# A change to a kernel

A Trainium2 kernel in raw Bass. Each change is traced through the code before it is run; then its result is given, and at the end why.

## The inputs

From the reference program:

~~~python
kernel_name = 'mk_xattn_ffn_d2_seqx_r4_d4caa7'
~~~

The reference program's inputs, by name, type and shape:

~~~text
x: float32 [32, 112, 256]
ctx_1024: float32 [32, 375, 256]
L0_xattn_Wk: float32 [256, 256]
L0_xattn_Wv: float32 [256, 256]
L0_xattn_bv: float32 [256]
L0_xattn_Wq: float32 [256, 256]
L0_xattn_bq: float32 [256]
L0_xattn_Wo: float32 [256, 256]
L0_xattn_bo: float32 [256]
L0_ffn_gate_kernel: float32 [256, 16]
L0_ffn_gate_bias: float32 [16]
L0_ffn_w_gate: float32 [16, 256, 128]
L0_ffn_w_up: float32 [16, 256, 128]
L0_ffn_w_down: float32 [16, 128, 256]
L0_ffn_sw_gate: float32 [256, 256]
L0_ffn_sw_up: float32 [256, 256]
L0_ffn_sw_down: float32 [256, 256]
L1_xattn_Wq: float32 [256, 256]
L1_xattn_bq: float32 [256]
L1_xattn_Wk: float32 [256, 256]
L1_xattn_bk: float32 [256]
L1_xattn_Wv: float32 [256, 256]
L1_xattn_bv: float32 [256]
L1_xattn_Wo: float32 [256, 256]
L1_xattn_bo: float32 [256]
L1_ffn_ew: float32 [6, 3]
L1_ffn_act_w: float32 [6]
L1_ffn_We: float32 [20, 256, 256]
L1_ffn_be: float32 [20, 256]
L1_ffn_Wq: float32 [6, 256, 256]
L1_ffn_Wk: float32 [6, 256, 256]
L1_ffn_Wv: float32 [6, 256, 256]
L1_ffn_Wo: float32 [6, 256, 256]
L1_ffn_ln_g: float32 [256]
L1_ffn_ln_b: float32 [256]
~~~

## The kernel

This version passes the check below. Parts that the changes do not touch are left out, as marked.

~~~python
from contextlib import ExitStack
import concourse.bass as bass
import numpy as np
from concourse import mybir
ALU = mybir.AluOpType
ACT = mybir.ActivationFunctionType
AX = mybir.AxisListType.X
F32 = mybir.dt.float32
BF16 = mybir.dt.bfloat16
I32 = mybir.dt.int32
P = 128
B, S, D = 32, 112, 256
SC = 375
NT, CT = 3, 125
NB = 4
T = NB * S
G = B // NB
DC = D // P
E, M = 16, 128
NG, GE = 4, 4
XH, XD = 16, 16
NODES, PREV = 6, 5
FH, FD = 8, 32
STRIPS = 4
L0_EPS, DAG_EPS = 1e-5, 1e-6
MASKED = -1e30
DAG = []
_at = 0
for _c in range(NODES):
    _n = min(_c + 1, PREV)
    DAG.append(((_c - 1, _at + _n - 1), (_c - _n, _at), (_c - _n + _n // 2, _at + _n // 2)))
    _at += _n
# ... lines 33 to 38 stand in the diff
SETS, _n = [], 0
for _w in range(WINDOWS):
    SETS.append([(_n + i, *s) for i, s in enumerate(window_sets(_w))])
    _n += len(SETS[-1])
def lag(w):
# ... lines 44 to 59 stand in the diff
    with ExitStack() as ctx:
        def sb(name, shape, dt=F32):
            return ctx.enter_context(nc.sbuf_tensor(name, shape, dt))
        def sem(name):
            return ctx.enter_context(nc.semaphore(name))
        bank = [ctx.enter_context(nc.psum_tensor(f"bank{i}", [P, 512], F32)) for i in range(8)]
        x2_dram = nc.dram_tensor("x2_scratch", [B * S, D], F32, kind="Internal").ap()
        x_wq, x_wk, x_wv, x_wo = (sb(f"x_w{n}", [P, DC, D]) for n in "qkvo")
        f_edge = sb("f_edge", [P, NODES, DC, D])
        f_wq = sb("f_wq", [P, NODES, DC, D])
        f_kk = sb("f_kk", [P, NODES, DC, D])
        f_vv = sb("f_vv", [P, NODES, DC, D])
        f_wo = sb("f_wo", [P, NODES, DC, D])
        ident = sb("ident", [P, P])
        causal = sb("causal", [S, S])
# ... lines 75 to 78 left out
        bo1 = sb("bo1", [S, D])
        ln_g = sb("ln_g", [S, D])
        ln_b = sb("ln_b", [S, D])
        half_mask = sb("half_mask", [P, 2])
        bq0 = sb("bq0", [P, DC])
        raw_bq0, raw_bv0 = sb("raw_bq0", [P, DC]), sb("raw_bv0", [P, DC])
        bq1, bk1, bv1 = sb("bq1", [P, DC]), sb("bk1", [P, DC]), sb("bv1", [P, DC])
        bq1_half = sb("bq1_half", [P, 2, DC])
        ewc = sb("ewc", [P, NODES, 3])
        actw = sb("actw", [P, NODES])
        be_in = sb("be_in", [P, 3, NODES, DC])
        be_q = sb("be_q", [P, NODES, DC])
        be_kv = sb("be_kv", [P, 2, NODES, DC])
# ... lines 92 to 94 left out
        def cut(*shape):
            n = int(np.prod(shape))
            v = arena[:, at[0]:at[0] + n]
            at[0] += n
            assert at[0] <= ARENA, at[0]
            names = "abcd"[:len(shape)]
            if len(shape) == 1:
                return v
            return v.rearrange(f"p ({' '.join(names)}) -> p {' '.join(names)}", **dict(zip(names, shape)))
# ... lines 104 to 114 left out
        xg, xn, x1, xb = cut(NB, D), cut(NB, D), cut(NB, D), cut(NB, D)
# ... lines 116 to 134 left out
        yg, x3 = cut(NB, D), cut(NB, D)
        cT = cut(DC, T)
        node = [cut(DC, T) for _ in range(NODES + 1)]
        keys = cut(DC, NB, STRIPS, S)
        qhT = cut(2, DC, T)
        aT = cut(DC, T)
        vx = cut(2, NB, D)
        vv = cut(NB, D)
        SLOTS = 3
# ... lines 144 to 150 stand in the diff
        mv = sb("mv", [S, NB, 2])
        rs_v, rs_y, rs_t = sb("rs_v", [S, NB]), sb("rs_y", [S, NB]), sb("rs_t", [S, NB])
        RING = 8
        nmax, nbias = sb("nmax", [S, RING, NB]), sb("nbias", [S, RING, NB])
        rsum, rinv = sb("rsum", [S, RING, NB]), sb("rinv", [S, RING, NB])
        setup_loaded = sem("setup_loaded")
        fused = sem("fused")
        fused_copied = sem("fused_copied")
        loaded = sem("loaded")
        inputs_used = sem("inputs_used")
        vec = sem("vec")
        norm_ready = sem("norm_ready")
        turned = sem("turned")
        xnT_ready = sem("xnT_ready")
        q_ps, q_ready = sem("q_ps"), sem("q_ready")
# ... lines 166 to 168 left out
        o_ps, o_ready = sem("o_ps"), sem("o_ready")
        out_ps = sem("out_ps")
        bias_added = sem("bias_added")
        logit_ps, sig_ready = sem("logit_ps"), sem("sig_ready")
        comb_ready, combT_ps, combT_ready = sem("comb_ready"), sem("combT_ps"), sem("combT_ready")
        gu_ps, th_ready = sem("gu_ps"), sem("th_ready")
        h1_done, h2_done = sem("h1_done"), sem("h2_done")
        cb_ps, inter_ready, down_ps = sem("cb_ps"), sem("inter_ready"), sem("down_ps")
        k_ps, k_ready = sem("k_ps"), sem("k_ready")
        v_ps, v_ready = sem("v_ps"), sem("v_ready")
        e_ps, e_ready = sem("e_ps"), sem("e_ready")
        rinv_ready, normed = sem("rinv_ready"), sem("normed")
        x3_ready, node_ready = sem("x3_ready"), sem("node_ready")
# ... lines 182 to 187 stand in the diff
            q_ps, q_ready, s_ps, max_ready, exp_done, t_ps, t_copied, o_ps, o_ready, out_ps,
# ... lines 189 to 213 stand in the diff
                for s in per_iteration:
                    sp.sem_clear(s)
                for s in engines or (go_pe, go_act, go_dve, go_pool):
                    sp.sem_inc(s, 1)
            n = [0]
            def load(dst, src):
                n[0] += 16
                sp.dma_start(dst, src).then_inc(setup_loaded, 16)
# ... lines 222 to 283 left out
            with sp.Fori(0, G - 1) as g:
# ... lines 285 to 287 left out
                sp.wait_ge(loaded, LOADS)
                release()
            store_group(G - 1, x2_dram, xn)
            def load_group2(g):
                sp.dma_start(yg[0:S], x2_dram[bass.ds(g * T, T), :].rearrange("(b s) d -> s b d", s=S)).then_inc(loaded, 16)
                for c in range(DC):
                    sp.dma_start(cT[:, c].rearrange("p (b s) -> p b s", b=NB),
                                 a["ctxT"][c * P:(c + 1) * P, bass.ds(g * NB * SC, NB * SC)].rearrange(
                                     "p (b s) -> p b s", b=NB)[:, :, 0:S]).then_inc(loaded, 16)
            release(go_pool)
            sp.wait_ge(result, 1)
# ... lines 299 to 318 stand in the diff
            pe.wait_ge(setup_loaded, counts["setup"])
            jobs = [(wq0, wk0), (wv0, wo0)] + [(weT[:, i], wkv[:, i]) for i in range(2 * NODES)]
            for i, (lhsT, rhs) in enumerate(jobs):
# ... lines 322 to 346 left out
            def go():
                pe.wait_ge(go_pe, 1)
                pe.sem_clear(go_pe)
            def turn(k):
# ... lines 351 to 370 left out
            with pe.Fori(0, G):
# ... lines 372 to 407 left out
                for k in range(E + 3):
# ... lines 409 to 429 left out
                    if k >= 1:
                        pe.wait_ge(inter_ready, k)
                        for b in range(NB):
                            last = mm(bank[b // 2][0:S, (b % 2) * D:(b % 2 + 1) * D],
                                      inter[:, (k - 1) % 2, b * S:(b + 1) * S], w_down[:, k - 1, :],
# ... lines 435 to 508 stand in the diff
                                                       node[NODES][:, i, h * TH + b * S:h * TH + (b + 1) * S], ident[:, :])
                    last.then_inc(fin_ps, 1)
            def scores(w, n, c, b, par):
                if n >= 3:
                    pe.wait_ge(exp_done, n - 2)
                last = mm(bank[n % 3][0:S, 0:T], qhT[:, par, c, b * S:(b + 1) * S],
                          keys[:, c, b].rearrange("p j s -> p (j s)"), start=True, stop=(w >= 2))
                if w < 2:
                    last = mm(bank[n % 3][0:S, 0:T], ident_h[0:S],
                              causal_h[0:S], start=False, stop=True)
                last.then_inc(s_ps, 1)
# ... lines 520 to 527 left out
            def weigh(w, n, c, b, par):
                pe.wait_ge(t_copied, n + 1)
                for j in range(STRIPS):
                    col = c * P + 32 * j
                    last = mm(bank[6][32 * j:32 * j + 32, c * TH + b % HB * S:c * TH + (b % HB + 1) * S],
# ... lines 533 to 570 stand in the diff
                act.wait_ge(go_act, 1)
                act.sem_clear(go_act)
            def take_turned(k, dst):
                act.wait_ge(turned, k + 1)
                for c in range(DC):
                    nc.scalar.activation(dst[:, c, :], bank[c][:, 0:T], ACT.Identity).then_inc(xnT_ready, 1)
            with act.Fori(0, G):
                go()
                take_turned(0, xnT)
                for o in range(DC):
                    act.wait_ge(q_ps, o + 1)
                    nc.scalar.activation(qT[:, o, :], bank[2 + o][:, 0:T], ACT.Identity,
                                         bias=bq0[:, o:o + 1]).then_inc(q_ready, 1)
                for b in range(NB):
                    act.wait_ge(max_ready, b + 1)
                    nc.scalar.activation(pr0[0:S, b, :], bank[4 + b][0:S, 0:SC], ACT.Exp, bias=nbias[:, 0, b:b + 1],
                                         scale=float(D) ** -0.5, accum_out=rsum[:, 0, b:b + 1]).then_inc(exp_done, 1)
                act.wait_ge(o_ps, NB)
                for c in range(DC):
                    nc.scalar.activation(oT[:, c, :], bank[2 + c][:, 0:T], ACT.Identity).then_inc(o_ready, 1)
                take_turned(1, xnT)
                act.wait_ge(logit_ps, 1)
                nc.scalar.activation(sig[0:S], bank[2][0:S, 0:NB * E].rearrange("p (b e) -> p b e", b=NB),
                                     ACT.Tanh, scale=0.5).then_inc(sig_ready, 1)
                for k in range(E + 2):
                    act.wait_ge(gu_ps, k + 1)
                    if k >= 2:
# ... lines 598 to 620 stand in the diff
                            n = SETS[w][i][0]
                            act.wait_ge(max_ready, n + 1)
                            if n >= SLOTS:
                                act.wait_ge(normed, n - SLOTS + 1)
                            for j in range(STRIPS):
                                last = nc.scalar.activation(
# ... lines 627 to 638 stand in the diff
            chain = [0]
            def link(ins):
                chain[0] += 1
                ins.then_inc(vec, 1)
                dve.wait_ge(vec, chain[0])
# ... lines 644 to 669 stand in the diff
                V.tensor_scalar(bq1_half[:, par, :], bq1[:], half_mask[:, par:par + 1], None, ALU.mult)
            V.tensor_tensor(be_q[:], be_in[:, 0], ewc[:, :, 0:1].to_broadcast([P, NODES, DC]), ALU.mult)
            dsts = [score0[:], value0[:]] + [f_kk[:, i] for i in range(NODES)] + [f_vv[:, i] for i in range(NODES)]
            for i, dst in enumerate(dsts):
                dve.wait_ge(fused, i + 1)
                V.tensor_copy(dst, bank[i % 8][:, :].rearrange("p (c n) -> p c n", c=DC)).then_inc(fused_copied, 1)
# ... lines 676 to 684 left out
            def route():
# ... lines 686 to 715 left out
                link(V.scalar_tensor_tensor(comb[0:S], rank[0:S], 3.5, s64, ALU.is_lt, ALU.mult))
                link(V.tensor_reduce(csum[0:S], comb[0:S], axis=AX, op=ALU.add))
                link(V.tensor_scalar(csum[0:S], csum[0:S], 1e-20, None, ALU.add))
                link(V.reciprocal(csum[0:S], csum[0:S]))
                V.scalar_tensor_tensor(comb[0:S], comb[0:S], 2.5, csum[0:S].unsqueeze(2).to_broadcast([S, NB, E]),
# ... lines 721 to 727 stand in the diff
                    V.tensor_scalar(nbias[:, 0, b:b + 1], nmax[:, 0, b:b + 1], -float(D) ** -0.5, None,
                                    ALU.mult).then_inc(max_ready, 1)
                for b in range(NB):
# ... lines 731 to 735 left out
                link(V.reciprocal(rinv[:, 0, :], rsum[:, 0, :]))
                dve.wait_ge(bias_added, 1)
                for b in range(NB):
                    dve.wait_ge(out_ps, b // 2 + 1)
                    last = V.scalar_tensor_tensor(x1[0:S, b, :], bank[b // 2][0:S, (b % 2) * D:(b % 2 + 1) * D],
# ... lines 741 to 747 stand in the diff
                    dve.wait_ge(th_ready, k + 1)
                    if k >= 2:
                        dve.wait_ge(inter_ready, k - 1)
                    V.scalar_tensor_tensor(h1[:, k % 2, :], th[:, k % 2, :], 1.0, bank[4 + k % 2][:, 0:T],
                                           ALU.add, ALU.mult).then_inc(h1_done, 1)
# ... lines 753 to 758 left out
                    else:
                        V.scalar_tensor_tensor(h2[:, k % 2, :], h1[:, k % 2, :], 0.5, bank[6 + k % 2][:, 0:T],
                                               ALU.mult, ALU.mult).then_inc(h2_done, 1)
                        dve.wait_ge(h2_done, k - 1)
                        dve.wait_ge(cb_ps, k - 1)
                        V.tensor_tensor(inter[:, k % 2, :], h2[:, k % 2, :], bank[2 + k % 2][:, 0:T], ALU.mult).then_inc(inter_ready, 1)
                    if k == 0:
                        dve.wait_ge(combT_ps, 1)
                        V.tensor_copy(combT[0:E, :], bank[3][0:E, 0:T]).then_inc(combT_ready, 1)
                dve.wait_ge(down_ps, E + 2)
# ... lines 769 to 854 stand in the diff
                            V.tensor_reduce(nbias[:, n % RING, :], bank[n % 3][0:S, 0:T].rearrange(
                                "p (j s) -> p j s", j=STRIPS), axis=AX, op=ALU.max, negate=True).then_inc(max_ready, 1)
                        if 1 <= i <= len(SETS[w]):
                            n = SETS[w][i - 1][0]
                            dve.wait_ge(exp_done, n + 1)
                            if n >= RING:
                                dve.wait_ge(normed, n - RING + 1)
                            V.reciprocal(rinv[:, n % RING, :], rsum[:, n % RING, :]).then_inc(rinv_ready, 1)
                        if i == 1 and w:
# ... lines 864 to 886 stand in the diff
                rows_add(xb, xg, bias0, bias_added)
            go()
            nc.gpsimd.memset(keys[:], 0.0)
# ... lines 890 to 900 stand in the diff
                            pool.wait_ge(t_ps, n - SLOTS + 1)
                        nc.gpsimd.tensor_tensor(
                            pn[0:S, n % SLOTS, :].rearrange("p (j s) -> p j s", j=STRIPS),
# ... lines 904 to 912 stand in the diff
    f = {k: np.asarray(v) for k, v in inputs.items()}
    def t(w):
        return np.swapaxes(w, -1, -2)
    def col(b):
        return t(b.reshape(*b.shape[:-1], DC, P))
# ... lines 918 to 944 left out
~~~

## The check

Each version is built for the chip and then run in the instruction-level simulator with its race detector on. The run must end, and the outputs must be finite and agree with the reference within bounds. A version can fail by a data race, a semaphore race, a deadlock, NaN or inf, wrong values, a read of memory that it has not written, or a refusal by the build. The simulator fills memory that was never written with NaN and refuses most reads of bytes that still belong to an earlier tile.

## Change 1, to the kernel above

~~~diff
--- before.py
+++ after.py
@@ -33,6 +33,7 @@
 HB = NB // 2
 TH = HB * S
 WINDOWS = 2 * (NODES + 1)
+LAST = WINDOWS
 def window_sets(w):
     batches = range(w % 2 * HB, w % 2 * HB + HB)
     return [(c, b, par) for c in range(DC) for b in batches for par in range(2 if w < 2 else 1)]
@@ -44,16 +45,20 @@
     return 3 if w < 2 else 2
 def steps(w):
     return len(SETS[w]) + lag(w)
-def pieces(r):
-    if r <= 0:
-        return {6: ["turn"], 8: ["queries"], 9: ["keys"], 10: ["values"]}
-    if r == 1:
-        return {2: ["out"], 7: ["turn"], 8: ["edge", "keys"], 9: ["queries"], 10: ["values"]}
-    if r == 2:
-        return {2: ["out"], 5: ["turn", "edge", "keys", "queries", "values"]}
-    if r < WINDOWS - 1:
-        return {0: ["keys"], 2: ["out"], 3: ["edge"], 4: ["queries"], 5: ["values"]}
-    return {2: ["out"], 4: ["final"]}
+def pieces(w):
+    if w == 0:
+        return {1: [("out", LAST)], 5: [("turn", 0)], 7: [("final", LAST)],
+                8: [("keys", 0), ("queries", 0)], 9: [("values", 0)]}
+    if w == 1:
+        return {2: [("out", 1)], 7: [("turn", 1)], 8: [("edge", 1), ("keys", 1)], 9: [("queries", 1)], 10: [("values", 1)]}
+    if w == 2:
+        return {2: [("out", 2)], 5: [(name, 2) for name in ("turn", "edge", "keys", "queries", "values")]}
+    if w < WINDOWS - 1:
+        return {0: [("keys", w)], 2: [("out", w)], 3: [("edge", w)], 4: [("queries", w)], 5: [("values", w)]}
+    return {0: [("keys", -1)], 2: [("out", w)], 3: [("values", -1)], 4: [("final", w)], 5: [("turn", -1), ("queries", -1)]}
+ORDER = [piece for w in range(WINDOWS) for i in range(len(SETS[w]) + 3) for piece in pieces(w).get(i, [])]
+NODE_OUTS = [r for name, r in ORDER if name == "out" and (r == LAST or r > 2)]
+NORMS = {LAST: 0, 1: HB, 2: 2 * HB, -1: 3 * HB, WINDOWS - 1: 3 * HB + NB}
 def rows(ap):
     return ap.rearrange("(c p) n -> p c n", p=P)
 def build(nc, a, out):
@@ -144,7 +149,7 @@
         pr, pn = cut(SLOTS, STRIPS * S), cut(SLOTS, STRIPS * S)
         pT = cut(SLOTS, STRIPS * S)
         ynT = cut(DC, T)
-        yn = cut(NB, D)
+        yn, yf = cut(NB, D), cut(NB, D)
         ident_h = cut(S // 2).bitcast(BF16)
         causal_h = cut(STRIPS * S // 2).bitcast(BF16)
         stats = sb("stats", [S, NB, 6])
@@ -182,6 +187,8 @@
         fin_ps = sem("fin_ps")
         result = sem("result")
         stored = sem("stored")
+        result_stored = sem("result_stored")
+        yf_free = sem("yf_free")
         go_pe, go_act, go_dve, go_pool = sem("go_pe"), sem("go_act"), sem("go_dve"), sem("go_pool")
         per_iteration = [
             setup_loaded, fused, fused_copied, loaded, inputs_used, vec, norm_ready, turned, xnT_ready,
@@ -189,25 +196,17 @@
             bias_added, logit_ps, sig_ready, comb_ready, combT_ps, combT_ready, gu_ps, th_ready, h1_done,
             h2_done, cb_ps, inter_ready, down_ps, k_ps, k_ready, v_ps, v_ready, e_ps, e_ready,
             rinv_ready, normed, x3_ready, node_ready, fin_ps, result, stored,
+            yf_free,
         ]
         counts = {}
         block = ctx.enter_context(nc.Block())
         PROJECTION_BANKS = (4, 5, 7)
-        order = [(name, r) for r in range(-1, WINDOWS + 1) for names in pieces(r).values() for name in names]
         def projection_bank(name, r):
-            return bank[PROJECTION_BANKS[order.index((name, r)) % 3]]
-        def key_strips(engine, r, bk, strips):
-            h, c = 1 - r % 2, (r - 1) // 2
-            for j, o in [(j, o) for j in strips for o in range(DC)]:
-                p = slice(32 * j, 32 * j + 32)
-                dst = keys[p, o, h * HB:(h + 1) * HB, j, :]
-                src = bk[p, o * TH:(o + 1) * TH].rearrange("p (b s) -> p b s", b=HB)
-                bias = bk1[p, o:o + 1] if r <= 0 else be_kv[p, 0, c, o:o + 1]
-                scale = 1.0 if r <= 0 else ewc[p, c, 1:2]
-                if engine is nc.scalar:
-                    engine.activation(dst, src, ACT.Identity, bias=bias, scale=scale).then_inc(k_ready, 1)
-                else:
-                    engine.tensor_scalar(dst, src, scale, bias, ALU.mult, ALU.add).then_inc(k_ready, 1)
+            return bank[PROJECTION_BANKS[ORDER.index((name, r)) % 3]]
+        def nth(name, r, alone):
+            return 1 if alone else [q for what, q in ORDER if what == name].index(r) + 1
+        def nth_node(r, alone):
+            return 1 if alone else NODE_OUTS.index(r) + 1
         @block.sync
         def _(sp):
             def release(*engines):
@@ -299,20 +298,39 @@
             LOADS2 = 16 * (1 + DC)
             load_group2(0)
             sp.wait_ge(loaded, LOADS2)
+            release(go_pe, go_act, go_dve)
+            for s in (k_ready, v_ready, q_ready):
+                sp.wait_ge(s, 1)
             release()
-            def store_halves(g):
-                for h in range(2):
-                    sp.wait_ge(result, h + 1)
-                    sp.dma_start(out[bass.ds(g * T + h * TH, TH), :].rearrange("(b s) d -> s b d", s=S),
-                                 x3[0:S, h * HB:(h + 1) * HB]).then_inc(stored, 16)
-                sp.wait_ge(stored, 32)
-            with sp.Fori(0, G - 1) as g:
+            def store_half(g, h):
+                sp.dma_start(out[bass.ds(g * T + h * TH, TH), :].rearrange("(b s) d -> s b d", s=S),
+                             yf[0:S, h * HB:(h + 1) * HB]).then_inc(result_stored, 16)
+            def group2(g, first, last):
+                if not first:
+                    sp.wait_ge(result, 1)
+                    store_half(g - 1, 1)
                 sp.wait_ge(inputs_used, 1)
-                load_group2(g + 1)
-                store_halves(g)
-                sp.wait_ge(loaded, LOADS2)
+                if last:
+                    sp.sem_inc(loaded, LOADS2)
+                else:
+                    load_group2(g + 1)
+                if not first:
+                    sp.wait_ge(result_stored, 32)
+                    sp.sem_clear(result_stored)
+                sp.sem_inc(yf_free, 1)
+                sp.wait_ge(result, 2)
+                store_half(g, 0)
+                for s, name in ((k_ready, "keys"), (v_ready, "values"), (q_ready, "queries")):
+                    sp.wait_ge(s, nth(name, -1, False))
+                sp.wait_ge(o_ready, WINDOWS)
                 release()
-            store_halves(G - 1)
+            group2(0, True, False)
+            with sp.Fori(1, G - 1) as g:
+                group2(g, False, False)
+            group2(G - 1, False, True)
+            sp.wait_ge(result, 1)
+            store_half(G - 1, 1)
+            sp.wait_ge(result_stored, 32)
         @block.tensor
         def _(pe):
             mm = nc.tensor.matmul
@@ -435,74 +453,71 @@
                                       start=(k == 1 and b % 2 == 0), stop=(k == E + 2), skip_group_check=True)
                         last.then_inc(down_ps, 1)
             readouts = []
-            def next_bank(s, n):
+            def next_bank(name, r, s, n):
                 if len(readouts) >= 3:
                     pe.wait_ge(*readouts[-3])
                 readouts.append((s, n))
-                return bank[PROJECTION_BANKS[(len(readouts) - 1) % 3]]
+                return projection_bank(name, r)
             def project_half(bk, w, xT, h, done):
                 for o in range(DC):
                     for i in range(DC):
                         last = mm(bk[:, o * TH:(o + 1) * TH], w[:, i, o * P:(o + 1) * P], xT[:, i, h * TH:(h + 1) * TH],
                                   start=(i == 0), stop=(i == DC - 1))
                 last.then_inc(done, 1)
-            def piece(name, r):
+            def project_half_tokens(bk, xT, w, h, done):
+                for b in range(HB):
+                    for i in range(DC):
+                        last = mm(bk[0:S, b * D:(b + 1) * D], xT[:, i, h * TH + b * S:h * TH + (b + 1) * S], w[:, i, :],
+                                  start=(i == 0), stop=(i == DC - 1))
+                last.then_inc(done, 1)
+            def piece(name, r, alone=False):
                 h = 1 - r % 2
                 c = (r - 1) // 2
+                n = nth(name, r, alone)
                 if name == "keys":
-                    bk = next_bank(k_ready, DC * STRIPS * (r + 2))
-                    if r <= 0:
-                        project_half(bk, x_wk, cT, h, k_ps)
-                    else:
-                        project_half(bk, f_kk[:, c], node[DAG[c][1][0] + 1], h, k_ps)
+                    bk = next_bank(name, r, k_ready, n)
+                    w, src = (x_wk, cT) if r <= 0 else (f_kk[:, c], node[DAG[c][1][0] + 1])
+                    project_half(bk, w, src, h, k_ps)
                 elif name == "values":
-                    bk = next_bank(v_ready, 2 * (r + 2) if r <= 0 else 4 + r)
-                    src, w = (cT, x_wv) if r <= 0 else (node[DAG[c][2][0] + 1], f_vv[:, c])
+                    bk = next_bank(name, r, v_ready, n)
+                    w, src = (x_wv, cT) if r <= 0 else (f_vv[:, c], node[DAG[c][2][0] + 1])
+                    project_half_tokens(bk, src, w, h, v_ps)
+                elif name == "turn":
+                    bk = next_bank(name, r, xnT_ready, n)
                     for b in range(HB):
-                        for i in range(DC):
-                            last = mm(bk[0:S, b * D:(b + 1) * D], src[:, i, h * TH + b * S:h * TH + (b + 1) * S],
-                                      w[:, i, :], start=(i == 0), stop=(i == DC - 1))
-                    last.then_inc(v_ps, 1)
-                elif name == "turn":
-                    bk = next_bank(xnT_ready, r + 2)
-                    for b in range(HB):
-                        pe.wait_ge(norm_ready, HB * (r + 1) + b + 1)
+                        if r:
+                            pe.wait_ge(norm_ready, (0 if alone else NORMS[r]) + b + 1)
                         for i in range(DC):
                             last = nc.tensor.transpose(bk[:, i * TH + b * S:i * TH + (b + 1) * S],
                                                        yn[0:S, h * HB + b, i * P:(i + 1) * P], ident[0:S, 0:S])
                     last.then_inc(turned, 1)
                 elif name == "queries":
+                    bk = next_bank(name, r, q_ready, n)
                     if r <= 0:
-                        bk = next_bank(q_ready, 2 * DC * (r + 2))
-                        pe.wait_ge(xnT_ready, r + 2)
+                        pe.wait_ge(xnT_ready, nth("turn", r, alone))
                         project_half(bk, x_wq, ynT, h, q_ps)
                     else:
-                        bk = next_bank(q_ready, 4 * DC + r)
-                        pe.wait_ge(e_ready, DC * r)
+                        pe.wait_ge(e_ready, nth("edge", r, alone))
                         project_half(bk, f_wq[:, c], node[c + 1], h, q_ps)
                 elif name == "edge":
-                    bk = next_bank(e_ready, DC * r)
+                    bk = next_bank(name, r, e_ready, n)
                     if r <= 2:
-                        pe.wait_ge(xnT_ready, r + 2)
+                        pe.wait_ge(xnT_ready, nth("turn", r, alone))
                     else:
-                        pe.wait_ge(node_ready, DC * (r - 2))
+                        pe.wait_ge(node_ready, nth_node(r, alone))
                     project_half(bk, f_edge[:, c], node[c], h, e_ps)
                 elif name == "out":
+                    if r < LAST:
+                        pe.wait_ge(o_ready, r)
                     if r <= 2:
-                        bk = next_bank(x3_ready, r)
-                        pe.wait_ge(o_ready, DC * r)
-                        for b in range(HB):
-                            for i in range(DC):
-                                last = mm(bk[0:S, b * D:(b + 1) * D], aT[:, i, h * TH + b * S:h * TH + (b + 1) * S],
-                                          x_wo[:, i, :], start=(i == 0), stop=(i == DC - 1))
-                        last.then_inc(out_ps, 1)
+                        bk = next_bank(name, r, x3_ready, r)
+                        project_half_tokens(bk, aT, x_wo, h, out_ps)
                     else:
-                        bk = next_bank(node_ready, DC * (r - 2))
-                        pe.wait_ge(o_ready, DC * r)
+                        bk = next_bank(name, r, node_ready, nth_node(r, alone))
                         project_half(bk, f_wo[:, c - 1], aT, h, out_ps)
                 elif name == "final":
-                    bk = next_bank(norm_ready, HB * (r - 8))
-                    pe.wait_ge(node_ready, DC * (r - 2))
+                    bk = next_bank(name, r, norm_ready, (0 if alone else NORMS[r]) + HB)
+                    pe.wait_ge(node_ready, nth_node(r, alone))
                     for b in range(HB):
                         for i in range(DC):
                             last = nc.tensor.transpose(bk[0:S, b * D + i * P:b * D + (i + 1) * P],
@@ -533,38 +548,43 @@
                               vx[0:S, par, b, col:col + 32] if w < 2 else vv[0:S, b, col:col + 32],
                               pT[0:S, n % SLOTS, j * S:(j + 1) * S], start=(par == 0), stop=(par == 1 or w >= 2))
                 last.then_inc(o_ps, 1)
-            phase = 2
+            go()
+            for name in ("keys", "values", "turn", "queries"):
+                if name == "queries":
+                    pe.wait_ge(v_ready, 1)
+                readouts.clear()
+                piece(name, -1, alone=True)
             with pe.Fori(0, G):
                 readouts.clear()
                 go()
-                for names in pieces(-1).values():
-                    piece(names[0], -1)
                 for w in range(WINDOWS):
                     sets = SETS[w]
-                    pe.wait_ge(k_ready, DC * STRIPS * (w + 1))
-                    pe.wait_ge(q_ready, 2 * DC * (w + 1) if w <= 1 else 4 * DC + w - 1)
+                    if w:
+                        pe.wait_ge(k_ready, w)
+                        pe.wait_ge(q_ready, w)
                     for i in range(steps(w)):
                         t, o = i - lag(w), i - lag(w) - 1
                         if i == 0 and w:
                             turn_probs(SETS[w - 1][-1][0])
-                        if o == 0:
-                            pe.wait_ge(v_ready, 2 * (w + 1) if w <= 1 else 4 + w - 1)
-                            if w >= 1:
-                                pe.wait_ge(o_ready, DC * w)
+                        if i < len(sets):
+                            scores(w, *sets[i])
+                        if o == 0 and w:
+                            pe.wait_ge(v_ready, w)
+                            pe.wait_ge(o_ready, w)
                         if o >= 0:
                             weigh(w, *sets[o])
-                        if i < len(sets):
-                            scores(w, *sets[i])
                         if i == 1 and w:
                             weigh(w - 1, *SETS[w - 1][-1])
                         if 0 <= t < len(sets) - 1:
                             turn_probs(sets[t][0])
-                        for name in pieces(w).get(i, []):
-                            piece(name, w)
+                        for name, r in pieces(w).get(i, []):
+                            piece(name, r)
                 turn_probs(SETS[-1][-1][0])
                 weigh(WINDOWS - 1, *SETS[-1][-1])
-                piece("out", WINDOWS)
-                piece("final", WINDOWS)
+            go()
+            readouts.clear()
+            piece("out", LAST, alone=True)
+            piece("final", LAST, alone=True)
         @block.scalar
         def _(act):
             def go():
@@ -598,23 +618,38 @@
                         act.wait_ge(h1_done, k - 1)
                     nc.scalar.activation(th[:, k % 2, :], bank[4 + k % 2][:, 0:T], ACT.Tanh,
                                          scale=0.5).then_inc(th_ready, 1)
-            def evacuate(name, r):
+            def take_keys(r, alone=False):
+                h, c = 1 - r % 2, (r - 1) // 2
+                bk = projection_bank("keys", r)
+                act.wait_ge(k_ps, nth("keys", r, alone))
+                for j, o in [(j, o) for j in range(STRIPS) for o in range(DC)]:
+                    p = slice(32 * j, 32 * j + 32)
+                    last = nc.scalar.activation(
+                        keys[p, o, h * HB:(h + 1) * HB, j, :], bk[p, o * TH:(o + 1) * TH].rearrange("p (b s) -> p b s", b=HB),
+                        ACT.Identity, bias=bk1[p, o:o + 1] if r <= 0 else be_kv[p, 0, c, o:o + 1],
+                        scale=1.0 if r <= 0 else ewc[p, c, 1:2])
+                last.then_inc(k_ready, 1)
+            def take_values(r):
+                h, c = 1 - r % 2, (r - 1) // 2
+                act.wait_ge(v_ps, nth("values", r, False))
+                nc.scalar.activation(vv[0:S, h * HB:(h + 1) * HB, :],
+                                     projection_bank("values", r)[0:S, :].rearrange("p (b d) -> p b d", b=HB),
+                                     ACT.Identity, scale=ewc[0:S, c, 2:3]).then_inc(v_ready, 1)
+            def take_queries(r, alone=False):
                 h = 1 - r % 2
-                bk = projection_bank(name, r)
-                if name == "keys":
-                    act.wait_ge(k_ps, r + 2)
-                    key_strips(nc.scalar, r, bk, (0, 1))
-                elif name == "queries" and r <= 0:
-                    act.wait_ge(q_ps, r + 2)
-                    for o in range(DC):
-                        for par in range(2):
-                            nc.scalar.activation(qhT[:, par, o, h * TH:(h + 1) * TH], bk[:, o * TH:(o + 1) * TH],
-                                                 ACT.Identity, scale=half_mask[:, par:par + 1],
-                                                 bias=bq1_half[:, par, o:o + 1]).then_inc(q_ready, 1)
+                bk = projection_bank("queries", r)
+                act.wait_ge(q_ps, nth("queries", r, alone))
+                for o in range(DC):
+                    for par in range(2):
+                        last = nc.scalar.activation(qhT[:, par, o, h * TH:(h + 1) * TH], bk[:, o * TH:(o + 1) * TH],
+                                                    ACT.Identity, scale=half_mask[:, par:par + 1],
+                                                    bias=bq1_half[:, par, o:o + 1])
+                last.then_inc(q_ready, 1)
+            go()
+            take_keys(-1, alone=True)
+            take_queries(-1, alone=True)
             with act.Fori(0, G):
                 go()
-                for names in pieces(-1).values():
-                    evacuate(names[0], -1)
                 for w in range(WINDOWS):
                     for i in range(steps(w) + 1):
                         if i < len(SETS[w]):
@@ -627,12 +662,16 @@
                                     pr[0:S, n % SLOTS, j * S:(j + 1) * S], bank[n % 3][0:S, j * S:(j + 1) * S], ACT.Exp,
                                     bias=nbias[:, n % RING, j:j + 1], accum_out=rsum[:, n % RING, j:j + 1])
                             last.then_inc(exp_done, 1)
-                        if i == 2:
-                            for name in pieces(w).get(0, []):
-                                evacuate(name, w)
-                        if i >= 2:
-                            for name in pieces(w).get(i - 1, []):
-                                evacuate(name, w)
+                        due = pieces(w).get(0, []) if i == 2 else []
+                        due = due + (pieces(w).get(i - 1, []) if i >= 2 else [])
+                        for name, r in due:
+                            if name == "keys":
+                                take_keys(r)
+                            elif name == "values" and r > 0:
+                                take_values(r)
+                            elif name == "queries" and r <= 0:
+                                take_queries(r)
+            go()
         @block.vector
         def _(dve):
             V = nc.vector
@@ -644,26 +683,36 @@
             def go():
                 dve.wait_ge(go_dve, 1)
                 dve.sem_clear(go_dve)
-                chain[0] = 0
-            def layernorm(dst, src, eps, k, n=NB):
-                if k:
-                    dve.wait_ge(norm_ready, n * k)
+                chain[0] = normalized[0] = 0
+            normalized = [0]
+            def norm_stats(src):
+                n = src.shape[1]
+                if normalized[0]:
+                    dve.wait_ge(norm_ready, normalized[0])
                 for b in range(n):
                     last = V.bn_stats(stats[:, b, :], src[0:S, b, :])
                 link(last)
                 for b in range(n):
                     last = V.bn_aggr(mv[:, b, :], stats[:, b, :])
                 link(last)
-                link(V.tensor_scalar(rs_v[:], mv[:, :, 1], eps, None, ALU.add))
-                link(V.tensor_single_scalar(rs_y[:].bitcast(I32), rs_v[:].bitcast(I32), 1, ALU.arith_shift_right))
-                link(V.tensor_scalar(rs_y[:].bitcast(I32), rs_y[:].bitcast(I32), -1.0, float(0x5F3759DF), ALU.mult, ALU.add))
+            def norm_rsqrt(eps, n):
+                v, y, t = rs_v[:, 0:n], rs_y[:, 0:n], rs_t[:, 0:n]
+                link(V.tensor_scalar(v, mv[:, 0:n, 1], eps, None, ALU.add))
+                link(V.tensor_single_scalar(y.bitcast(I32), v.bitcast(I32), 1, ALU.arith_shift_right))
+                link(V.tensor_scalar(y.bitcast(I32), y.bitcast(I32), -1.0, float(0x5F3759DF), ALU.mult, ALU.add))
                 for _ in range(3):
-                    link(V.tensor_tensor(rs_t[:], rs_v[:], rs_y[:], ALU.mult))
-                    link(V.scalar_tensor_tensor(rs_t[:], rs_t[:], -0.5, rs_y[:], ALU.mult, ALU.mult))
-                    link(V.scalar_tensor_tensor(rs_y[:], rs_t[:], 1.5, rs_y[:], ALU.add, ALU.mult))
-                for b in range(n):
+                    link(V.tensor_tensor(t, v, y, ALU.mult))
+                    link(V.scalar_tensor_tensor(t, t, -0.5, y, ALU.mult, ALU.mult))
+                    link(V.scalar_tensor_tensor(y, t, 1.5, y, ALU.add, ALU.mult))
+            def norm_apply(dst, src):
+                for b in range(src.shape[1]):
                     V.tensor_scalar(dst[0:S, b, :], src[0:S, b, :], mv[:, b, 0:1], rs_y[:, b:b + 1],
                                     ALU.subtract, ALU.mult).then_inc(norm_ready, 1)
+                normalized[0] += src.shape[1]
+            def layernorm(dst, src, eps):
+                norm_stats(src)
+                norm_rsqrt(eps, src.shape[1])
+                norm_apply(dst, src)
             dve.wait_ge(setup_loaded, counts["setup"])
             link(V.tensor_scalar(half_mask[:], half_mask[:], float(XD) ** -0.5, None, ALU.mult))
             for par in range(2):
@@ -721,7 +770,7 @@
                                        ALU.mult, ALU.mult).then_inc(comb_ready, 1)
             with dve.Fori(0, G):
                 go()
-                layernorm(xn, xg, L0_EPS, 0)
+                layernorm(xn, xg, L0_EPS)
                 for b in range(NB):
                     dve.wait_ge(s_ps, b + 1)
                     link(V.tensor_reduce(nmax[:, 0, b:b + 1], bank[4 + b][0:S, 0:SC], axis=AX, op=ALU.max))
@@ -741,7 +790,7 @@
                                                   rinv[:, 0, b:b + 1], xb[0:S, b, :], ALU.mult, ALU.add)
                 last.then_inc(inputs_used, 1)
                 dve.wait_ge(inputs_used, 1)
-                layernorm(xn, x1, L0_EPS, 1)
+                layernorm(xn, x1, L0_EPS)
                 dve.wait_ge(sig_ready, 1)
                 route()
                 for k in range(E + 2):
@@ -769,86 +818,87 @@
                 for h in range(2):
                     V.tensor_tensor(xn[0:S, 2 * h:2 * h + 2, :], bank[h][0:S, :].rearrange("p (b d) -> p b d", b=2),
                                     x1[0:S, 2 * h:2 * h + 2, :], ALU.add).then_inc(result, 1)
-            def evacuate(name, r):
+            def evacuate(name, r, alone=False):
                 h = 1 - r % 2
                 c = (r - 1) // 2
                 bk = projection_bank(name, r)
                 batches, cols = slice(h * HB, (h + 1) * HB), slice(h * TH, (h + 1) * TH)
                 by_batch = bk[0:S, :].rearrange("p (b d) -> p b d", b=HB)
                 by_chunk = bk[:, 0:T].rearrange("p (c s) -> p c s", c=DC)
-                if name == "keys":
-                    dve.wait_ge(k_ps, r + 2)
-                    key_strips(V, r, bk, (2, 3))
-                elif name == "values":
-                    dve.wait_ge(v_ps, r + 2)
-                    if r <= 0:
-                        for par in range(2):
-                            halves = "p (s w d) -> p s w d"
-                            V.tensor_copy(
-                                vx[0:S, par, batches, :].rearrange("p b n -> p (b n)").rearrange(halves, w=2, d=XD)[:, :, par, :],
-                                bk[0:S, :].rearrange(halves, w=2, d=XD)[:, :, par, :]).then_inc(v_ready, 1)
-                    else:
-                        V.tensor_scalar(vv[0:S, batches, :], by_batch, ewc[0:S, c, 2:3], None,
-                                        ALU.mult).then_inc(v_ready, 1)
+                if name == "values" and r <= 0:
+                    dve.wait_ge(v_ps, nth(name, r, alone))
+                    for par in range(2):
+                        halves = "p (s w d) -> p s w d"
+                        last = V.tensor_copy(
+                            vx[0:S, par, batches, :].rearrange("p b n -> p (b n)").rearrange(halves, w=2, d=XD)[:, :, par, :],
+                            bk[0:S, :].rearrange(halves, w=2, d=XD)[:, :, par, :])
+                    last.then_inc(v_ready, 1)
                 elif name == "turn":
-                    dve.wait_ge(turned, r + 2)
+                    dve.wait_ge(turned, nth(name, r, alone))
                     V.tensor_copy((ynT if r <= 0 else node[0])[:, :, cols], by_chunk).then_inc(xnT_ready, 1)
                 elif name == "queries" and r >= 1:
-                    dve.wait_ge(q_ps, r + 2)
+                    dve.wait_ge(q_ps, nth(name, r, alone))
                     V.tensor_scalar(qhT[:, 0, :, cols], by_chunk, float(FD) ** -0.5, None, ALU.mult).then_inc(q_ready, 1)
                 elif name == "edge":
                     dve.wait_ge(e_ps, r)
                     for o in range(DC):
-                        V.tensor_scalar(node[c + 1][:, o, cols], by_chunk[:, o, :], ewc[:, c, 0:1],
-                                        be_q[:, c, o:o + 1], ALU.mult, ALU.add).then_inc(e_ready, 1)
+                        last = V.tensor_scalar(node[c + 1][:, o, cols], by_chunk[:, o, :], ewc[:, c, 0:1],
+                                               be_q[:, c, o:o + 1], ALU.mult, ALU.add)
+                    last.then_inc(e_ready, 1)
                 elif name == "out":
-                    dve.wait_ge(out_ps, r)
+                    dve.wait_ge(out_ps, nth(name, r, alone))
                     if r <= 2:
-                        dve.wait_ge(bias_added, 1)
+                        dve.wait_ge(bias_added, r)
                         V.tensor_tensor(x3[0:S, batches, :], by_batch, x3[0:S, batches, :], ALU.add).then_inc(x3_ready, 1)
                         dve.wait_ge(x3_ready, r)
-                        layernorm(yn[:, batches], x3[:, batches], L0_EPS, r + 1, HB)
+                        layernorm(yn[:, batches], x3[:, batches], L0_EPS)
                     else:
                         for o in range(DC):
-                            V.scalar_tensor_tensor(node[c][:, o, cols], by_chunk[:, o, :], actw[:, c - 1:c],
-                                                   node[c][:, o, cols], ALU.mult, ALU.add).then_inc(node_ready, 1)
+                            last = V.scalar_tensor_tensor(node[c][:, o, cols], by_chunk[:, o, :], actw[:, c - 1:c],
+                                                          node[c][:, o, cols], ALU.mult, ALU.add)
+                        last.then_inc(node_ready, 1)
             def take_output(r):
                 h, c = 1 - r % 2, (r - 1) // 2
                 dve.wait_ge(o_ps, SETS[r - 1][-1][0] + 1)
                 for o in range(DC):
                     bias = bv1[:, o:o + 1] if r <= 2 else be_kv[:, 1, c - 1, o:o + 1]
-                    V.tensor_scalar(aT[:, o, h * TH:(h + 1) * TH], bank[6][:, o * TH:(o + 1) * TH], bias, None,
-                                    ALU.add).then_inc(o_ready, 1)
+                    last = V.tensor_scalar(aT[:, o, h * TH:(h + 1) * TH], bank[6][:, o * TH:(o + 1) * TH], bias, None,
+                                           ALU.add)
+                last.then_inc(o_ready, 1)
             def copy_probs(n):
                 dve.wait_ge(t_ps, n + 1)
                 if n >= SLOTS:
                     dve.wait_ge(o_ps, n - SLOTS + 1)
                 V.tensor_copy(pT[0:S, n % SLOTS, :], bank[3][0:S, 0:T]).then_inc(t_copied, 1)
-            def finish(r):
+            def finish(r, alone=False):
                 h = 1 - r % 2
                 batches = slice(h * HB, (h + 1) * HB)
-                dve.wait_ge(fin_ps, r - 12)
+                dve.wait_ge(fin_ps, nth("final", r, alone))
+                if r < LAST:
+                    dve.wait_ge(yf_free, 1)
                 src = projection_bank("final", r)[0:S, :].rearrange("p (b d) -> p b d", b=HB)
-                layernorm(yn[:, batches], src, DAG_EPS, r - 9, HB)
-                dve.wait_ge(norm_ready, HB * (r - 8))
-                link(V.tensor_tensor(yn[0:S, batches], yn[0:S, batches], ln_g[:].unsqueeze(1).to_broadcast([S, HB, D]),
+                layernorm(yf[:, batches], src, DAG_EPS)
+                dve.wait_ge(norm_ready, normalized[0])
+                link(V.tensor_tensor(yf[0:S, batches], yf[0:S, batches], ln_g[:].unsqueeze(1).to_broadcast([S, HB, D]),
                                      ALU.mult))
-                dve.wait_ge(bias_added, 3)
-                V.tensor_tensor(x3[0:S, batches], yn[0:S, batches], x3[0:S, batches], ALU.add).then_inc(result, 1)
+                if r < LAST:
+                    dve.wait_ge(bias_added, 3)
+                V.tensor_tensor(yf[0:S, batches], yf[0:S, batches], x3[0:S, batches], ALU.add).then_inc(result, 1)
+            go()
+            layernorm(yn, yg, L0_EPS)
+            for name in ("values", "turn"):
+                evacuate(name, -1, alone=True)
             with dve.Fori(0, G):
                 go()
-                for h in range(2):
-                    layernorm(yn[:, h * HB:(h + 1) * HB], yg[:, h * HB:(h + 1) * HB], L0_EPS, h, HB)
-                for names in pieces(-1).values():
-                    evacuate(names[0], -1)
                 for w in range(WINDOWS):
                     for i in range(steps(w) + 1):
                         t = i - lag(w)
                         if i == 0 and w:
                             copy_probs(SETS[w - 1][-1][0])
-                        if i >= 2:
-                            for name in pieces(w).get(i - 1, []):
-                                evacuate(name, w)
+                        due = pieces(w).get(0, []) if i == 2 else []
+                        due = due + (pieces(w).get(i - 1, []) if i >= 2 else [])
+                        for name, r in due:
+                            evacuate(name, r)
                         if i < len(SETS[w]):
                             n = SETS[w][i][0]
                             dve.wait_ge(s_ps, n + 1)
@@ -864,23 +914,31 @@
                             take_output(w)
                         if 0 <= t < len(SETS[w]) - 1:
                             copy_probs(SETS[w][t][0])
-                        if i == 3:
-                            for name in pieces(w).get(0, []):
-                                evacuate(name, w)
-                            if w == 2:
-                                V.tensor_copy(rs_t[:, 0:1], rs_y[:, 0:1]).then_inc(inputs_used, 1)
+                        if (w, i) == (0, 9):
+                            finish(LAST)
+                        if (w, i) == (2, 4):
+                            V.tensor_copy(rs_t[:, 0:1], rs_y[:, 0:1]).then_inc(inputs_used, 1)
+                        if (w, i) == (WINDOWS - 4, 2):
+                            dve.wait_ge(loaded, 16 * (1 + DC))
+                            norm_stats(yg)
+                        if (w, i) == (WINDOWS - 3, 2):
+                            norm_rsqrt(L0_EPS, NB)
+                        if (w, i) == (WINDOWS - 2, 2):
+                            norm_apply(yn, yg)
+                        if (w, i) == (WINDOWS - 1, 5):
+                            finish(WINDOWS - 1)
                 copy_probs(SETS[-1][-1][0])
-                take_output(WINDOWS)
-                finish(WINDOWS - 1)
-                evacuate("out", WINDOWS)
-                finish(WINDOWS)
+                take_output(LAST)
+            go()
+            evacuate("out", LAST, alone=True)
+            finish(LAST, alone=True)
         @block.gpsimd
         def _(pool):
             def go():
                 pool.wait_ge(go_pool, 1)
                 pool.sem_clear(go_pool)
-            def rows_add(dst, src, bias, done, n=NB):
-                nc.gpsimd.tensor_tensor(dst[0:S], src[0:S], bias[:].unsqueeze(1).to_broadcast([S, n, D]),
+            def rows_add(dst, src, bias, done):
+                nc.gpsimd.tensor_tensor(dst[0:S], src[0:S], bias[:].unsqueeze(1).to_broadcast([S, NB, D]),
                                         ALU.add).then_inc(done, 1)
             with pool.Fori(0, G):
                 go()
@@ -890,11 +948,21 @@
             nc.gpsimd.memset(vx[0:S], 0.0)
             nc.gpsimd.tensor_copy(ident_h[0:S], ident[0:S, 0:S])
             nc.gpsimd.tensor_copy(causal_h[0:S].rearrange("p (j s) -> p j s", j=STRIPS),
-                                  causal[:].unsqueeze(1).to_broadcast([S, STRIPS, S])).then_inc(result, 1)
+                                  causal[:].unsqueeze(1).to_broadcast([S, STRIPS, S]))
+            for tile in (aT, node[NODES], x3):
+                last = nc.gpsimd.memset(tile[:], 0.0)
+            last.then_inc(result, 1)
+            def half_rows(dst, src, bias, h):
+                batches = slice(h * HB, (h + 1) * HB)
+                nc.gpsimd.tensor_tensor(dst[0:S, batches], src[0:S, batches], bias[:].unsqueeze(1).to_broadcast([S, HB, D]),
+                                        ALU.add).then_inc(bias_added, 1)
             with pool.Fori(0, G):
                 go()
-                rows_add(x3, yg, bo1, bias_added)
+                half_rows(x3, yg, bo1, 0)
                 for w in range(WINDOWS):
+                    if w == 1:
+                        pool.wait_ge(result, 1)
+                        half_rows(x3, yg, bo1, 1)
                     for n, *_ in SETS[w]:
                         pool.wait_ge(rinv_ready, n + 1)
                         if n >= SLOTS:
@@ -904,9 +972,9 @@
                             pr[0:S, n % SLOTS, :].rearrange("p (j s) -> p j s", j=STRIPS),
                             rinv[:, n % RING, :].unsqueeze(2).to_broadcast([S, STRIPS, S]), ALU.mult).then_inc(normed, 1)
                     if w in (2, 3):
-                        h = w - 2
-                        pool.wait_ge(norm_ready, HB * (3 + h))
-                        rows_add(x3[:, h * HB:(h + 1) * HB], x3[:, h * HB:(h + 1) * HB], ln_b, bias_added, HB)
+                        pool.wait_ge(norm_ready, NORMS[w - 1] + HB)
+                        half_rows(x3, x3, ln_b, w - 2)
+            go()
 def kernel(**inputs):
     from concourse import bacc
     from concourse.bass_utils import run_bass_kernel_spmd
~~~

### Trace

1. Hunks in order.
- Constants: `pieces`, `ORDER`, `NODE_OUTS` and `NORMS` are rebuilt. Pieces `-1` and `LAST` cross the group boundary.
- Arena: `yf` is added, 4 KiB per partition.
- Semaphores: `result_stored` (outside `per_iteration`) and `yf_free`. `key_strips` goes; `nth` and `nth_node` appear.
- Sync: `group2`, `store_half` and a prologue release.
- PE: counts are one per piece, `scores` comes before `weigh`, and there is a prologue and an epilogue.
- ACT: takes all keys, the values with r > 0, and the queries with r <= 0.
- DVE: the layernorm is split in three, `finish` writes `yf`, and `yg` is normalized in windows 10 to 12.
- Pool: memsets of `aT`, `node[NODES]`, `x3`; `half_rows` per half.

2. Bank order. WINDOWS = 14. ORDER indices in window 0: out14 0, turn0 1, final14 2, keys0 3, queries0 4, values0 5. Window 1 holds 6..11 and window 2 holds 12..17. Windows 3..12 have five each, 18..67. Window 13: keys-1 68, out13 69, values-1 70, final13 71, turn-1 72, queries-1 73. PE issues them in this order (window 0 has steps 0..10, later ones 0..5), so `readouts[-3]` is always the last user of the same bank. Out14, turn0 and final14 open a group in banks 4, 5, 7 with no wait. The last users there are turn-1 (4), queries-1 (5) and final13 (7). `sp.wait_ge(s, nth(name, -1, False))` on `q_ready` covers the first two, since queries-1 waits for `xnT_ready`; `result` 2 covers the third. In the prologue keys use 7, values 5, turn 4, queries 5; the reuse of 5 is closed by `pe.wait_ge(v_ready, 1)`.

3. Counts. Keys, values and queries each run r = 0..12 and then -1, so `nth` is r+1, and 14 for -1. Window w waits `k_ready` >= w, which is piece w-1, the right half. Out: `nth` is 1 for LAST and r+1 otherwise, and all outs increment `out_ps`. `NODE_OUTS` is 14, 3..13, giving 1, 2..12; final13 waits 12, and there are 12 increments. Turns are 0, 1, 2, -1 at 1..4. Edges are 1..12, matching `dve.wait_ge(e_ps, r)`.

4. `norm_ready`. finish(LAST) brings it to 2, out1 to 4, out2 to 6, `norm_apply(yn, yg)` to 10, finish(13) to 12. NORMS gives 0, 2, 4, 6, 10, which agrees. Pool waits for 4 and 6 before adding `ln_b`. Is `mv` or `rs_y` overwritten between windows 10 and 12? The only layernorms are in windows 0, 1, 2 and 13, and the `rs_t` copy is at (2,4). No.

5. Can two engines' increments meet one wait? `v_ready` 1 is DVE, 2..13 ACT, 14 DVE. Values1 is issued after PE passed `v_ready` >= 1, and values-1 (window 13, i=3) after `pe.wait_ge(v_ready, w)` with 13 at o == 0 of the same i. `q_ready` is 1 ACT, 2..13 DVE, 14 ACT, and PE waits 1 and 13 at the window starts first. Ordered.

6. Deadlock, window 0. PE i=7 issues final14; i=8 keys0 and queries0 wait for out14 and turn0, evacuated at DVE i=2 and i=6. At i=9 values0 waits `norm_ready` 2. DVE at i=9 first does `copy_probs` of set 6, whose transpose PE issues at i=9 ahead of that piece, then `finish(LAST)` waits `fin_ps` 1, already issued. No cycle. Pool at window 1 waits `result` 1, which this finish gives.

7. Window 1 and 2. Out1 needs `o_ready` 1 from take_output at DVE i=1; `weigh` of the previous last set follows scores i=1, for which DVE waits only `s_ps`. Window 2, i=5: turn2 needs norms 5 and 6 (DVE i=3). Edge2 waits `xnT_ready` 3, done at DVE i=6. Keys2 waits out2's `x3_ready`, queries2 turn2, values2 edge2. DVE and ACT both have i=6. Closes.

8. Middle window w=7: keys at i=0, evacuated by ACT at i=2; out i=2, DVE i=3; edge i=3 waits `node_ready` and values6, which ACT took at i=6 of window 6; queries i=4; values i=5 waits out7. `scores` ahead of the `v_ready` wait only releases more work, since its own wait, `exp_done` n - 2, needs no `weigh` behind it. Values7 replaces the `vv` half read in window 6, whose last `weigh` PE issued at i=1.

9. Window 13. ACT writes keys half 0, last read by window 12's scores, earlier in PE order than `k_ps`. Values-1 writes `vx` half 0, read only in windows 0 and 1. Queries-1 writes `qhT` half 0 while window 13 reads half 1. Turn-1 waits norms 7 and 8, from window 12. DVE i=6 copies turn-1 before any wait on the last probabilities, so PE's `xnT_ready` 4 arrives.

10. Inputs. `inputs_used` at (2,4) follows out2's evacuation at (2,3), which waited `bias_added` 2, so pool has read both halves of `yg`; keys0 and values0 have read `cT`. The new load is awaited by `dve.wait_ge(loaded, 16 * (1 + DC))` in window 10; PE reads `cT` in window 13 only behind later DVE signals. In the last group `sp.sem_inc(loaded, LOADS2)` supplies 48 and old data is reused harmlessly.

11. `x3` and `yf`. Half 1 of `x3` is rewritten in window 1 after `result` 1; half 0 at group start after `result` 2. `bias_added` is 1 and 2 for `bo1`, 3 and 4 for `ln_b`; finish(13) is half 0 and waits 3. Half 1's fourth addition precedes pool's later `normed` work, and DVE passes signals that depend on it. `yf` half 0 is rewritten after `yf_free`, given after `result_stored` 32. Half 1 is rewritten in group g+1, after group g waited for its store. Group 0 issues only one store, 16; group 1 adds the other, 32, then clears. The epilogue also reaches 32.

12. First group: out14 and final14 run on data with no previous group. `aT`, `node[NODES]` and `x3` are zeroed, so the normalized result is finite, and sync skips its store. Whether the arena bytes are free of phase-1 use rests partly on left-out lines; `keys` is memset at the same point.

13. Release. Is any wait outstanding when sync clears? `o_ready` 14 follows DVE's last wait and PE's last `weigh`; `q_ready` 14 is ACT's last action; pool's last `normed` was consumed by PE. `result_stored` is not cleared there. Every engine has a prologue or first `go` and one final `go`, matching G + 1 releases (pool, too, beyond its own earlier one).

14. Operands and space. ACT's values read PSUM and write fp32 SBUF with a [S,1] scale; pool touches only SBUF. Phase-2 cuts add to 25816 floats, 103264 bytes. ARENA is left out, so its assertion cannot be checked; the visible persistent tensors add roughly 74 KB, below the 208 KiB the Trainium skill (SBUF) gives. The removed `phase` has no visible use.

15. No fault was found. The riskiest new access is `finish(LAST)` writing `yf` half 1 with no `yf_free` wait, closed by the previous group's `sp.wait_ge(result_stored, 32)`. The remaining risk lies in the unseen ARENA value and unseen lines. The forecast is a pass.

Verdict before the run: it passes the check (chance of passing: 82 in 100).

### Result

The version passed the check.

## Why change 1 passed

A near version deadlocked:

~~~text
DeadlockException: Deadlock detected!
simulate(): machine quiescent with 57 timeline(s) still parked — deadlock:
  core 0 I-1207: parked on SemWait { wait: SyncWait { sync_type: semaphore, id: 139, ant_name: Some("normed"), wait_mode: sem_ge_imm, wait_value: Some(1), wait_reg: None }, receive_overhead_ns: 29 }
  core 0 I-2494: parked on SemWait { wait: SyncWait { sync_type: semaphore, id: 112, ant_name: Some("max_ready"), wait_mode: sem_ge_imm, wait_value: Some(1), wait_reg: None }, receive_overhead_ns: 8 }
[cut]
~~~

From that version to this one (the hunks that bear on the fault; 6 others are left out):

~~~diff
--- before.py
+++ after.py
@@ -565,4 +567,6 @@
                         if i == 0 and w:
                             turn_probs(SETS[w - 1][-1][0])
+                        if i < len(sets):
+                            scores(w, *sets[i])
                         if o == 0 and w:
                             pe.wait_ge(v_ready, w)
~~~

In each window step with `i < len(sets)`, PE must issue the scores that start the softmax chain. The change deletes the old call after `weigh(w, *sets[o])` and puts back, earlier in the step, `if i < len(sets):` with `scores(w, *sets[i])`. That call does `last.then_inc(s_ps, 1)`. DVE waits `dve.wait_ge(s_ps, n + 1)` and then raises `max_ready`; ACT waits for that and raises `exp_done`. DVE then raises `rinv_ready`, and Pool's multiply raises `normed`. In window 0 the lag is 3, so PE issues sets 0 to 3 before the first `turn_probs`, and the chain can fill.

The near version lacks the new call, and its hunk shows none elsewhere. `s_ps` therefore stays at 0 in the group loop. The message shows a wait for `max_ready` at 1 (likely ACT, set 0) and one for `normed` at 1 (likely PE in `turn_probs`, whose body is left out). Both are first-set waits, which fits a chain that never started.

The rule comes from the code: every wait needs an increment that does not depend on it. The rest of the pass rests, among other things, on the bank order and the prologue's `pe.wait_ge(v_ready, 1)` of step 2, on piece counts that match `nth`, on `NORMS`, and on the stores of `yf` being awaited.

On a chip. No chip run of this version is shown, and a pass in the simulator leaves that open.

The trace in hindsight. The forecast was right. Steps 3 to 7 and 11 carry it, but none follows `s_ps` from `scores` to `normed`; step 8 only says the earlier call "only releases more work".

Step 2 is false in "window 0 has steps 0..10, later ones 0..5": window 1 also has 8 sets and lag 3, so 0..10.

Step 7 is incomplete in "DVE waits only `s_ps`", which holds for the reduction of those scores: before `take_output(1)` it also waits for `exp_done` 9 and `normed` 1, neither needing that `weigh`.

Step 13 is false in "matching G + 1 releases" for every engine: PE, ACT and DVE meet G + 2 in this phase, Pool G + 1 beyond its own earlier one; the counts still match.

Steps 12 and 14 rested partly on left-out lines; the pass settles the ARENA assertion and first-group values for the simulator.

To carry over. When a change moves a producer call within a software-pipelined loop, check that exactly one call remains per set, and follow its semaphore through each engine to the first wait that depends on it.
